# Reordering of TensorE statistics, spread and square-sum work inside each pipeline step, with matching VectorE order

A Trainium2 kernel in raw Bass, reviewed for correctness before it was run.

## The reference

~~~python
import numpy as np
import jax
import jax.numpy as jnp
def _softmax(x, axis=-1):
    return jax.nn.softmax(x, axis=axis)
def _gelu(x):
    return jax.nn.gelu(x, approximate=True)
def _silu(x):
    return jax.nn.silu(x)
def _sigmoid(x):
    return jax.nn.sigmoid(x)
def _layernorm(x, axis=-1, eps=1e-05):
    m = jnp.mean(x, axis=axis, keepdims=True)
    v = jnp.var(x, axis=axis, keepdims=True)
    return (x - m) / jnp.sqrt(v + eps)
def _scatter_add(tgt, idx, src, axis=0):
    return tgt.at[idx].add(src)
def _segment_sum(src, seg, n):
    return jax.ops.segment_sum(src, seg, n)
kernel_name = 'mk_metaformer_d1_conv_nchw128_r2_27ddea'
def setup_inputs(seed: int=0):
    np.random.seed(seed)
    _w = jnp.asarray
    def _rec_inputs():
        import jax
        import jax.numpy as jnp
        _gk = jax.random.key(seed)
        x = -7.109e-05 + 0.9999 * jax.random.normal(jax.random.fold_in(_gk, 1), (8, 64, 128, 128), jnp.float32)
        return x
    x = _rec_inputs()
    def _L0_conv_setup():
        import jax, jax.numpy as jnp
        import numpy as np
        C = 64
        GROUPS = 8
        EPS = 1e-05
        key = jax.random.key(seed)
        ks = jax.random.split(key, 7)
        x = jax.random.normal(ks[0], (8, C, 128, 128), dtype=jnp.float32)
        gn_w = jax.random.normal(ks[1], (C,), dtype=jnp.float32) * 0.02 + 1.0
        gn_b = jax.random.normal(ks[2], (C,), dtype=jnp.float32) * 0.02
        w1 = jax.random.normal(ks[3], (C, C), dtype=jnp.float32) * (1.0 / np.sqrt(C))
        b1 = jax.random.normal(ks[4], (C,), dtype=jnp.float32) * 0.02
        w2 = jax.random.normal(ks[5], (C, C), dtype=jnp.float32) * (1.0 / np.sqrt(C))
        b2 = jax.random.normal(ks[6], (C,), dtype=jnp.float32) * 0.02
        return {'x': x, 'gn_w': gn_w, 'gn_b': gn_b, 'w1': w1, 'b1': b1, 'w2': w2, 'b2': b2}
    _L0_conv_all = _L0_conv_setup()
    _L0_conv_in = {k: v for k, v in _L0_conv_all.items() if k in ('gn_w', 'gn_b', 'w1', 'b1', 'w2', 'b2')}
    del _L0_conv_all
    def _L0_ffn_setup():
        import jax, jax.numpy as jnp
        import numpy as np
        B, S, D, E, H, O, K = (256, 1024, 64, 32, 256, 64, 8)
        key = jax.random.key(seed)
        k0, k1, k2, k3 = jax.random.split(key, 4)
        x = jax.random.normal(k0, (B, S, D), dtype=jnp.float32)
        gate_w = jax.random.normal(k1, (E, D), dtype=jnp.float32) * (1.0 / np.sqrt(D))
        gate_b = jnp.zeros((E,), dtype=jnp.float32)
        weight1 = jax.random.uniform(k2, (E, D + 1, H), dtype=jnp.float32, minval=-1.0, maxval=1.0) * (1.0 / np.sqrt(D + 1))
        weight2 = jax.random.uniform(k3, (E, H + 1, O), dtype=jnp.float32, minval=-1.0, maxval=1.0) * (1.0 / np.sqrt(H + 1))
        return {'x': x, 'gate_w': gate_w, 'gate_b': gate_b, 'weight1': weight1, 'weight2': weight2}
    _L0_ffn_all = _L0_ffn_setup()
    _L0_ffn_in = {k: v for k, v in _L0_ffn_all.items() if k in ('gate_w', 'gate_b', 'weight1', 'weight2')}
    del _L0_ffn_all
    return {'x': x, 'L0_conv_gn_w': _L0_conv_in['gn_w'], 'L0_conv_gn_b': _L0_conv_in['gn_b'], 'L0_conv_w1': _L0_conv_in['w1'], 'L0_conv_b1': _L0_conv_in['b1'], 'L0_conv_w2': _L0_conv_in['w2'], 'L0_conv_b2': _L0_conv_in['b2'], 'L0_ffn_gate_w': _L0_ffn_in['gate_w'], 'L0_ffn_gate_b': _L0_ffn_in['gate_b'], 'L0_ffn_weight1': _L0_ffn_in['weight1'], 'L0_ffn_weight2': _L0_ffn_in['weight2']}
def reference(x, L0_conv_gn_w, L0_conv_gn_b, L0_conv_w1, L0_conv_b1, L0_conv_w2, L0_conv_b2, L0_ffn_gate_w, L0_ffn_gate_b, L0_ffn_weight1, L0_ffn_weight2):
    import jax
    import jax.numpy as jnp
    def _L0_conv_ref(x, gn_w, gn_b, w1, b1, w2, b2):
        import jax, jax.numpy as jnp
        import numpy as np
        C = 64
        GROUPS = 8
        EPS = 1e-05
        x_ifft = jnp.fft.ifft2(jnp.fft.fft2(x, axes=(-2, -1)), axes=(-2, -1)).real.astype(x.dtype)
        B, Ch, H, W = x_ifft.shape
        g = x_ifft.reshape(B, GROUPS, Ch // GROUPS, H, W)
        mean = g.mean(axis=(2, 3, 4), keepdims=True)
        var = g.var(axis=(2, 3, 4), keepdims=True)
        xn = ((g - mean) * jax.lax.rsqrt(var + EPS)).reshape(B, Ch, H, W)
        xn = xn * gn_w[None, :, None, None] + gn_b[None, :, None, None]
        h = jnp.einsum('oc,bchw->bohw', w1, xn) + b1[None, :, None, None]
        h = jax.nn.relu(h)
        ffn = jnp.einsum('oc,bchw->bohw', w2, h) + b2[None, :, None, None]
        return x_ifft + ffn
    def _L0_ffn_ref(x, gate_w, gate_b, weight1, weight2):
        import jax, jax.numpy as jnp
        import numpy as np
        B, S, D, E, H, O, K = (256, 1024, 64, 32, 256, 64, 8)
        Bn, Sn, Dn = x.shape
        logits = jnp.einsum('bsd,ed->bse', x, gate_w) + gate_b
        probs = jax.nn.softmax(logits, axis=1)
        vals, idx = jax.lax.top_k(probs.transpose(0, 2, 1), K)
        topv = vals.transpose(0, 2, 1)
        topi = idx.transpose(0, 2, 1)
        flat_idx = topi.reshape(Bn, K * E)
        gathered = jnp.take_along_axis(x, flat_idx[:, :, None], axis=1)
        gathered = gathered.reshape(Bn, K, E, Dn)
        pooled = jnp.einsum('bked,bke->bed', gathered, topv)
        ones = jnp.ones((E, Bn, 1), dtype=x.dtype)
        h = jnp.concatenate([pooled.transpose(1, 0, 2), ones], axis=-1)
        h = jax.nn.gelu(jnp.einsum('ebd,edh->ebh', h, weight1), approximate=False)
        h = jnp.concatenate([h, ones], axis=-1)
        out = jnp.einsum('ebh,eho->ebo', h, weight2)
        out = out.transpose(1, 0, 2)
        weighted = jnp.einsum('beo,bke->bkeo', out, topv).reshape(Bn, K * E, O)
        outputs = jnp.zeros((Bn, Sn, O), dtype=x.dtype)
        outputs = outputs.at[jnp.arange(Bn)[:, None], flat_idx].add(weighted)
        return outputs
    def _gn(v, G=32, eps=1e-05):
        B_, C_, H_, W_ = v.shape
        g = v.reshape(B_, G, C_ // G, H_, W_)
        m = jnp.mean(g, axis=(2, 3, 4), keepdims=True)
        s = jnp.var(g, axis=(2, 3, 4), keepdims=True)
        return ((g - m) / jnp.sqrt(s + eps)).reshape(v.shape)
    def _ln_c(v, eps=1e-06):
        m = jnp.mean(v, axis=1, keepdims=True)
        s = jnp.var(v, axis=1, keepdims=True)
        return (v - m) / jnp.sqrt(s + eps)
    def _ln_t(v, eps=1e-05):
        m = jnp.mean(v, axis=-1, keepdims=True)
        s = jnp.var(v, axis=-1, keepdims=True)
        return (v - m) / jnp.sqrt(s + eps)
    def _to_tokens(v):
        B_, C_, H_, W_ = v.shape
        return v.reshape(B_, C_, H_ * W_).transpose(0, 2, 1)
    def _from_tokens(t, like):
        B_, C_, H_, W_ = like.shape
        return t.transpose(0, 2, 1).reshape(B_, C_, H_, W_)
    x = x + _L0_conv_ref(_ln_c(x), L0_conv_gn_w, L0_conv_gn_b, L0_conv_w1, L0_conv_b1, L0_conv_w2, L0_conv_b2)
    t = _to_tokens(x)
    t = t + _L0_ffn_ref(_ln_t(t), L0_ffn_gate_w, L0_ffn_gate_b, L0_ffn_weight1, L0_ffn_weight2)
    x = _from_tokens(t, x)
    return x
_drawn_inputs = setup_inputs
def setup_inputs(seed=0):
    import zlib
    import numpy as np
    out = dict(_drawn_inputs(seed))
    spreads = {'L0_ffn_gate_b': (0.0, 0.8)}
    factors = {'L0_conv_gn_w': 7.238,
     'L0_conv_gn_b': 8.0,
     'L0_conv_b1': 21.524,
     'L0_conv_b2': 5.331,
     'L0_ffn_gate_w': 8.0,
     'L0_ffn_weight1': 8.0,
     'L0_ffn_weight2': 8.0}
    for name, (base, spread) in spreads.items():
        noise = np.random.default_rng([zlib.crc32(name.encode()), seed]).standard_normal(out[name].shape)
        drawn = base * np.exp(spread * noise) if base else spread * noise
        out[name] = jnp.asarray(drawn.astype(out[name].dtype))
    for name, factor in factors.items():
        out[name] = (out[name] * factor).astype(out[name].dtype)
    return out
~~~

## The kernel before

This version passed the check below.

Parts that the change does not touch are left out, as marked.

~~~python
from contextlib import ExitStack
import concourse.bass as bass
from concourse import mybir
F32 = mybir.dt.float32
F32R = mybir.dt.float32r
U32 = mybir.dt.uint32
ALU = mybir.AluOpType
ACT = mybir.ActivationFunctionType
AX = mybir.AxisListType
P = 128
C = 64
HALVES = 2
NB = 8
PIX = 128 * 128
HW = PIX // HALVES
CH = 512
SUB = 256
UN = 2 * CH
NU = HW // UN
NG = NU // 2
NE = 32
K = 8
HID = 256
EPS_C = 1e-6
EPS = 1e-5
GN_GROUP = 8
GATHERS = K * NE // P
PASSES = ((0, 6), (6, 8))
ADDS = ((0, 3), (3, 6), (6, 7), (7, 8))
SCATTERS = tuple((b, g) for b0 in (0, 3) for g in range(2) for b in range(b0, b0 + 3)) + ((6, 0), (7, 0), (6, 1), (7, 1))
PIECES = 4
PIECE = HW // 2 // PIECES
RING = 5
CAND = PIECES * K
MRG = 2 * CAND + PIECES
SQC = 3
C_JOBS = {(0, 0): 0, (0, 1): 1, (0, 2): 2, (1, 0): 3, (2, 0): 4, (2, 1): 5, (2, 2): 6, (3, 0): 7}
S_JOBS = {(4, 0): 0, (4, 1): 1, (4, 2): 2, (5, 0): 3, (5, 1): 4, (5, 2): 5, (6, 0): 6, (6, 1): 7}
L_JOBS = {(1, 1): 0, (1, 2): 1, (3, 1): 2, (3, 2): 3}
E_JOBS = {(7, 1): 0, (7, 2): 1}
M_JOB = (7, 0)
VALUES_AT = {1: 0, 2: 1, 3: 2, 4: 3}
PLACES_AT = {2: 0, 3: 1, 4: 2, 5: 3}
EXPLOG_AT = {3: 0, 4: 1, 5: 2, 6: 3}
LATE_ADDS = (6, 7)
DIAGS_AT, PAIR_AT, NORM_AT = (1, 2, 3), (2, 4, 5), (5, 6, 7)
def jobs_of(it):
    p1, tl = it + 1 < NB, 1 <= it <= NB
    jobs = {}
    if p1:
        jobs.update({at: ("C", k) for at, k in C_JOBS.items()})
        jobs.update({at: ("S", k) for at, k in S_JOBS.items()})
# ... lines 53 to 69 left out
def mean_count(n, k):
    return k // 2 + 1 if n == 0 else NG + 2 * (n - 1) + k // 4 + 1
def mk_metaformer_kernel(nc, x, gn_w, gn_b, w1T, b1, w2T, b2, gateT, gate_b, e_w1, e_w2, e_b2, *outs):
    ctx = ExitStack()
    with ctx:
        def sb(name, shape, dt=F32):
            return ctx.enter_context(nc.sbuf_tensor(name, shape, dt))
        def banks(name, n=1):
            return ctx.enter_context(nc.psum_tensor(name, [P, n * CH], F32))
        def sem(name):
            return ctx.enter_context(nc.semaphore(name))
# ... lines 81 to 170 left out
        h_banks, add_banks = (st1[:], pt, pd, pc), (lgp, st2[:])
        w_in, x_in = sem("w_in"), [sem(f"x_in{m}") for m in range(NG)]
        const_p, const_v, const_d, const_t = sem("const_p"), sem("const_v"), sem("const_d"), sem("const_t")
        sumx_done, mean_ready, mean_steps = sem("sumx_done"), sem("mean_ready"), sem("mean_steps")
# ... lines 175 to 200 left out
        pool_steps, const_steps = sem("pool_steps"), sem("const_steps")
        x_h = x.rearrange("b c (h m n) -> b h c m n", h=HALVES, m=NG)
        out_ts = [o.rearrange("(h u p t) c -> u p h (t c)", h=HALVES, u=NU, p=P) for o in outs]
        RSTD_STEPS, GN_STEPS, LN2_STEPS, TOP_STEPS, MRG_STEPS = 4, 7, 5, 13, 11
# ... lines 205 to 230 left out
        def _(sp):
            def load(b, m, slot):
                for h in range(HALVES):
                    sp.dma_start(xs[slot][C * h:C * h + C, 2 * UN * m:2 * UN * (m + 1)], x_h[b, h, :, m, :]).then_inc(x_in[m], 16)
            for m in range(NG):
                load(0, m, 0)
            for vec, src in enumerate((gn_w, gn_b, b1, b2)):
# ... lines 238 to 242 left out
            for h in range(HALVES):
# ... lines 244 to 246 left out
                sp.dma_start(gbd[r, NE * h:NE * h + NE], gateT).then_inc(w_in, 16)
            for m in range(NG):
                sp.wait_ge(sumx_done, m + 1)
                load(1, m, 1)
            def load_weights(part):
                e = slice(NE // 8 * part, NE // 8 * (part + 1))
                if part == 0:
                    sp.wait_ge(grp_done, 7 * NG)
                    sp.dma_start(eb2, e_b2).then_inc(ew_in, 16)
                sp.dma_start(ew1[:, e], e_w1[:, e]).then_inc(ew_in, 16)
# ... lines 257 to 260 left out
            def step(it, s):
                par, (b, u) = it % 2, (it, s - 1) if s else (it - 1, NU - 1)
                if b >= 0:
                    store(b, u)
                if it == NB - 1:
                    load_weights(s)
                if s == 0 and b >= 0 and it + 1 < NB:
                    sp.wait_ge(grp_done, NG * it)
                    sp.wait_ge(e_done, NU * it)
                    load(it + 1, NG - 1, 1 - par)
                if it + 2 < NB and s >= 3 and s % 2 == 1:
                    sp.wait_ge(grp_done, NG * it + (s - 3) // 2 + 1)
                    load(it + 2, (s - 3) // 2, par)
            for it in range(NB):
# ... lines 275 to 278 left out
        def _(pe):
# ... lines 280 to 310 left out
            def logits(b, par, u):
# ... lines 312 to 318 left out
                mm.then_inc(e_done, 1)
            def x1_sums(b, par, m):
                if m == 0:
                    wait(pe, var2_ready, b)
                if m == 2 and b == NB - 1:
                    pe.wait_ge(var2_ready, NB)
                pe.wait_ge(x1_done, NU * b + 2 * m + 2)
                sum_group(st2[:, 0:SUB], xs[par], m, NU, True)
            def x1_square_sums(b, m):
                pe.wait_ge(sqx_done, NU * b + 2 * m + 2)
                sum_group(st2[:, SUB:2 * SUB], sqx, m, 2, False).then_inc(grp_done, 1)
            def x_sums(n, m):
                if m == 0:
                    wait(pe, rstd_ready, n)
                pe.wait_ge(x_in[m], 32 * (n + 1))
                mm = sum_group(st1[:, 0:SUB], xs[n % 2], m, NU, True)
                if m % 2 == 1:
                    mm.then_inc(sumx_done, 1)
            def first_x_sums(m):
                pe.wait_ge(x_in[m], 32)
                wait(pe, mean_ready, m)
                sum_group(st2[:, 0:SUB], xs[0], m, NU, True).then_inc(sumx_done, 1)
            def xc_square_sums(n, m):
                pe.wait_ge(sqc_done, NU * n + 2 * m + 2)
                sum_group(st1[:, SUB:2 * SUB], sqc, m, SQC, n == 0).then_inc(sumsq_done, 1)
            def spread_at(it, at):
                if at in jobs_of(it):
                    spread_stat(it, *jobs_of(it)[at])
            def spread_stat(it, kind, k):
                n, t, out = it + 1, it - 1, bc
                if kind == "L" and k == 0:
                    pe.wait_ge(rstd2_ready, t + 1)
                if kind == "L" and k == 2 and it == NB - 1:
                    pe.wait_ge(eq_ready, 1)
                if kind == "E":
                    pe.wait_ge(rstd2_ready, NB + k // 2)
                if kind == "C":
                    pe.wait_ge(mean_ready, mean_count(n, k))
                    if n == 0:
                        pe.wait_ge(const_v, 2)
                if kind == "S" and k == 0:
                    pe.wait_ge(rstd_ready, n + 1)
                if it >= 0 and (kind, k) == jobs_of(it)[min(jobs_of(it))]:
                    pe.wait_ge(w1n_ready, 2 * min(it + 1, NB))
                if it < 0:
                    out = first_banks[k % 2]
                    wait(pe, bc_used, job_count(it, kind, k) - 2)
                else:
                    wait(pe, bc_used, job_count(it, kind, k) - 1)
                if kind == "M":
                    pe.wait_ge(cnd4_ready, k + 1)
                    if it == NB - 1:
                        pe.wait_ge(eq_ready, 3)
                    pe.matmul(mrg_p, fold[:].rearrange("p g e -> p (g e)"), cnd4[:].rearrange("p r c -> p (r c)"),
                              start=True, stop=True).then_inc(bc_filled, 1)
                    return
                if kind in ("L", "E"):
                    for h in range(2):
                        for w in range(2):
                            r, col = slice(C * w, C * w + C), P * (2 * k + h)
                            mm = pe.matmul(bc[:, CH * w + SUB * h:CH * w + SUB * h + SUB], spread2[r, col:col + P], rstd2_s[r, :],
                                           start=True, stop=True)
                    mm.then_inc(bc_filled, 1)
                    return
                for i in range(2):
                    for sl in range(2):
                        c, w = 2 * (k % 2) + sl, 2 * C * (2 * (k // 2) + i)
                        weights, stat = spread[32 * c:32 * c + 32, w:w + 2 * C], mean_s if kind == "C" else rstd_s
                        mm = pe.matmul(out[:, CH * sl + SUB * i:CH * sl + SUB * i + SUB], weights,
                                       stat[32 * c:32 * c + 32, :], start=True, stop=True)
                mm.then_inc(bc_filled, 1)
            def norm_sums(n):
                pe.wait_ge(gnred_ready, 2 * (n + 1))
                if n == 0:
                    pe.wait_ge(const_p, 2)
                    pe.wait_ge(w_in, 16 * 18)
                pe.matmul(gn_p, gsel[:], gs[:], start=True, stop=True).then_inc(gnps_done, 1)
            def norm_bias(n):
                pe.wait_ge(gnbias_ready, n + 1)
                pe.matmul(gnb_p, w1bd[:], gt[:, 7:8], start=True, stop=True).then_inc(gnps_done, 1)
            def step(it, s):
                par, n = it % 2, it + 1
                conv, p1 = it < NB, n < NB
                b, u = (it, s - 1) if s else (it - 1, NU - 1)
                if conv:
                    conv1(it, par, s)
                if b >= 0:
                    tokens(b, b % 2, u)
                if s == NU - 1 and p1:
                    norm_sums(n)
                if s != 4:
                    spread_at(it, (s, 0))
                if s == 0 and b >= 0:
                    x1_sums(b, b % 2, NG - 1)
                    x1_square_sums(b, NG - 1)
                if s == 1 and p1:
                    xc_square_sums(n, 0)
                if s == 2 and p1:
                    xc_square_sums(n, 1)
                if s in (2, 4, 6):
                    x1_sums(it, par, s // 2 - 1)
                if s in (3, 5, 7):
                    x1_square_sums(it, (s - 3) // 2)
                if s == 3 and p1:
                    xc_square_sums(n, 2)
                if conv:
                    conv2(it, s)
                if not p1 and s in PAIR_AT:
                    spread_pixels(PAIR_AT.index(s))
                if s == 4:
                    spread_at(it, (s, 0))
                else:
                    spread_at(it, (s, 1))
                if b >= 0:
                    logits(b, b % 2, u)
                if s == 4:
                    spread_at(it, (s, 1))
                if s == NU - 1 and p1:
                    norm_bias(n)
                if s in (0, 1) and p1:
                    x_sums(n, s + 2)
                if s == 3 and p1:
                    xc_square_sums(n, 3)
                if s in (4, 6) and n + 1 < NB:
                    x_sums(n + 1, s // 2 - 2)
                spread_at(it, (s, 2))
            def prologue():
                for m in range(NG):
                    first_x_sums(m)
                    for k in (2 * m, 2 * m + 1):
                        spread_stat(-1, "C", k)
                    if m >= 1:
                        xc_square_sums(0, m - 1)
                pe.wait_ge(w_in, 16 * 18)
                pe.matmul(lgp[:, 0:C], cen[:], gbd[:], start=True, stop=True).then_inc(const_t, 1)
                xc_square_sums(0, NG - 1)
                for k in range(NU):
                    spread_stat(-1, "S", k)
                x_sums(1, 0)
                norm_sums(0)
                x_sums(1, 1)
                norm_bias(0)
            def pool_rows(b0, b1):
                for b in range(b0, b1):
                    for g in range(GATHERS):
                        mm = pe.matmul(pc[0:C, NE * b:NE * b + NE], zs[:, b, g, :], esel[:],
                                       start=(g == 0), stop=(g == GATHERS - 1))
                mm.then_inc(pool_done, 1)
            def spread_pixels(p):
                pe.wait_ge(diag_ready, p + 1)
                pe.wait_ge(bc_used, job_count(7, "L", 1) if p == 0 else job_count(7, "L", 3) if p < 3 else job_count(8, "M", 7))
                wait(pe, eq_ready, p - 1)
                pe.matmul(bc_of[p % 2], ones[:], diags[p], start=True, stop=True).then_inc(pxr_done, 1)
            pe.wait_ge(const_v, 1)
            prologue()
            pe.wait_ge(const_v, 3)
            for it in range(NB):
                for s in range(NU):
                    step(it, s)
            def experts_in(p):
                pe.wait_ge(z_ready, p + 1)
                if p == 0:
                    pe.wait_ge(x1_done, NU * NB)
                pool_rows(*PASSES[p])
            def experts_up(p):
                pe.wait_ge(pooled_ready, p + 1)
                if p == 0:
                    pe.wait_ge(ebias_ready, 1)
                    pe.wait_ge(lcopy_done, NU * NB)
                for e in range(NE):
                    grp, slot = e // 4, e % 4
                    mm = pe.matmul(h_banks[grp // 2][32 * slot:32 * slot + 32, HID * (grp % 2):HID * (grp % 2) + HID],
                                   pool_f[:, NB * e:NB * e + 32], ew1[:, e, :], start=True, stop=True, skip_group_check=True)
                    if e % 8 == 7:
                        mm.then_inc(l1_done, 1)
            def experts_turn(p):
                for i in range(4):
                    pe.wait_ge(gelu_done, 4 * p + i + 1)
                    for k in range(4):
                        mm = pe.transpose(h_banks[i][:, P * k:P * k + P], hg[:, CH * i + P * k:CH * i + P * k + P], ident[:])
                    mm.then_inc(t2_done, 1)
            def experts_down(p):
                pe.wait_ge(ht_ready, 4 * p + 4)
                for e in range(0, NE, 2):
                    for k in range(2):
                        for par in range(2):
                            col = 32 * (2 * (e // 4) + k) + NB * ((e + par) % 4)
                            mm = pe.matmul(pd[C * par:C * par + C, NB * (e // 2):NB * (e // 2) + NB], ew2[:, e + par, k, :],
                                           ht[:, col:col + NB], start=(k == 0), stop=(k == 1), skip_group_check=True)
                mm.then_inc(l2_done, 1)
            def expert_rows(p):
                b0, b1 = PASSES[p]
                pe.wait_ge(eo_ready, p + 1)
                for b in range(b0, b1):
                    mm = pe.matmul(pt[:, C * (b - b0):C * (b - b0) + C], eot[:, P * b:P * b + P], id2[:], start=True, stop=True)
                mm.then_inc(ob_done, 1)
            def add_rows(i):
                pe.wait_ge(z_done, i // 2 + 1)
                pe.wait_ge(eq_ready, 3 + i // 2)
                if i < 2:
                    pe.wait_ge(lcopy_done, NU * NB)
                else:
                    pe.wait_ge(row_ready, i - 1)
                for b in range(*ADDS[i]):
                    for g in range(GATHERS):
                        col = GATHERS * C * (b - ADDS[i][0]) + C * g
# ... lines 525 to 528 left out
            tokens(NB - 1, 1, NU - 1)
            x1_sums(NB - 1, 1, NG - 1)
            experts_in(0)
            pe.wait_ge(ew_in, 16 * 17)
            for h in range(HALVES):
                mm = pe.matmul(pd[C * h:C * h + C, 0:NE], eb2, ident[0:NE, 0:NE], start=True, stop=True)
            mm.then_inc(pex_done, 1)
            x1_square_sums(NB - 1, NG - 1)
            logits(NB - 1, 1, NU - 1)
            experts_up(0)
# ... lines 539 to 555 left out
        def _(act):
# ... lines 557 to 583 left out
            def square_x1(b, par, u):
                act.wait_ge(x1_done, NU * b + u + 1)
                wait(act, grp_done, NG * b + u // 2)
                nc.scalar.activation(unit(sqx, u, 2), unit(xs[par], u), ACT.Square).then_inc(sqx_done, 1)
            def square_at(it, at):
                if at in jobs_of(it):
                    square_stat(it, *jobs_of(it)[at])
            def square_stat(it, kind, k):
                n = it + 1
                if kind == "C":
                    used(act, it, kind, k)
                    wait(act, sumsq_done, NG * n + (k - 1) // 2 if k >= SQC else NG * n)
                    nc.scalar.activation(unit(sqc, k, SQC), unit(us[n % 2], k), ACT.Square).then_inc(sqc_done, 1)
                if kind == "S":
# ... lines 598 to 607 left out
            def ln2_mean_square(f):
                act.wait_ge(grp_done, NG * (f + 1) if f < NB - 1 else NG * (NB - 1) + 2 * (f - NB + 2))
                nc.scalar.activation(ta[:], st2[:, 0:SUB], ACT.Square).then_inc(msq_done, 1)
            def ln2_rsqrt(t):
# ... lines 612 to 618 left out
            def ln1_rsqrt(n):
                act.wait_ge(sumsq_done, NG * (n + 1))
                if n == 0:
                    act.wait_ge(const_v, 2)
# ... lines 623 to 628 left out
            def step(it, s):
                par, n, t = it % 2, it + 1, it - 1
                p1 = n < NB
                b, u = (it, s - 1) if s else (it - 1, NU - 1)
                if s == 0 and b >= 0:
                    square_x1(b, b % 2, u)
                if s == 4 and p1:
                    ln1_rsqrt(n)
                relu(it, par, s)
                if s >= 1:
                    square_at(it, (s - 1, 2))
                if t >= 0 and s in EXPLOG_AT:
                    explog(t, EXPLOG_AT[s])
                if s == 6 and not p1:
                    ln2_rsqrt(NB - 1)
                if b >= 0:
                    token_copy(b, u)
                if s == NU - 1 and p1:
                    norm_rsqrt(n)
                if s == 0 and it >= 2:
# ... lines 649 to 652 left out
                if s == 0 and b >= 0:
                    ln2_mean_square(b)
                if s == 5 and not p1:
                    ln2_mean_square(NB - 1)
                if b >= 0:
# ... lines 658 to 660 left out
                square_at(it, (s, 1))
                if not p1 and s == NORM_AT[1]:
                    token_rsqrt(0, 0, 6)
            nc.scalar.preload_act_table_set("natural_log_exp_and_others")
# ... lines 665 to 694 left out
        def _(dve):
            def use_at(it, at):
                if at in jobs_of(it):
                    use_spread(it, *jobs_of(it)[at])
            def use_spread(it, kind, k):
                n, t = it + 1, it - 1
                stat = first_banks[k % 2] if it < 0 else bc
                dve.wait_ge(bc_filled, job_count(it, kind, k))
                if kind == "M":
# ... lines 704 to 711 left out
                elif kind == "C":
                    ins = nc.vector.tensor_tensor(unit(us[n % 2], k), unit(xs[n % 2], k), stat[:], ALU.subtract)
                else:
                    ins = nc.vector.tensor_tensor_reduce(unit(us[n % 2], k), unit(us[n % 2], k), stat[:], 1.0, 0.0,
                                                         ALU.mult, ALU.add, gsum[:, k:k + 1])
# ... lines 717 to 723 left out
            def mean(n, k):
                stat, count = st2 if n == 0 else st1, mean_count(n, k)
                link = Steps(dve, mean_steps, count - 1)
                dve.wait_ge(sumx_done, count)
# ... lines 728 to 754 left out
            def norm_weights(n):
# ... lines 756 to 764 left out
                assert link.n == GN_STEPS * (n + 1), link.n
            def norm_bias(n):
                nxt = n % 2
                dve.wait_ge(gnps_done, 2 * n + 2)
                nc.vector.tensor_tensor(b1n[:, nxt:nxt + 1], vecs[:, 2:3], gnb_p, ALU.subtract).then_inc(w1n_ready, 1)
            ln2 = Steps(dve, ln2_steps, 0)
            def ln2_variance(f):
                link = ln2
                dve.wait_ge(msq_done, f + 1)
                var = st2[:, SUB:2 * SUB] if f < NB - 1 else v2[:]
                link(nc.vector.scalar_tensor_tensor(out=var, in0=st2[:, SUB:2 * SUB], scalar=EPS, in1=ta[:],
                                                    op0=ALU.add, op1=ALU.subtract))
                nc.vector.tensor_scalar(v2[:], var, EPS, None, ALU.max).then_inc(var2_ready, 1)
            def ln2_rstd(f):
# ... lines 779 to 783 left out
                nc.vector.scalar_tensor_tensor(out=rstd2_s[:], in0=hi[:].bitcast(F32), scalar=second[:], in1=tb[:],
                                               op0=ALU.mult, op1=ALU.add).then_inc(rstd2_ready, 1)
                assert link.n == LN2_STEPS * (f + 1), link.n
            def top_values(t, i):
                link = Steps(dve, top_steps, TOP_STEPS * t + 2 * i)
                dve.wait_ge(bc_used, scaled(t, i))
                link(nc.vector.max(cnd[:, K * i:K * i + K], piece(t, i)))
            def top_places(t, i):
                link = Steps(dve, top_steps, TOP_STEPS * t + 2 * i + 1)
                link(nc.vector.max_index(top_i[:, K * i:K * i + K], cnd[:, K * i:K * i + K], piece(t, i)))
                nc.vector.tensor_scalar(nmax[:, i:i + 1], cnd[:, K * i:K * i + 1], -1.0, None, ALU.mult).then_inc(top_ready, 1)
            def candidates(t):
                link = Steps(dve, top_steps, TOP_STEPS * t + 2 * PIECES)
                pix = cnd[:, CAND:2 * CAND]
                link(nc.vector.tensor_scalar(top_hi[:], top_i[:], 0xFFFFFE00, None, ALU.bitwise_and))
                link(nc.vector.scalar_tensor_tensor(out=pix, in0=top_i[:], scalar=rowoff[:], in1=top_hi[:],
                                                    op0=ALU.add, op1=ALU.add))
                link(nc.vector.tensor_scalar(top_hi[:], top_i[:], SUB, None, ALU.bitwise_and))
                link(nc.vector.scalar_tensor_tensor(out=pix, in0=top_hi[:], scalar=float(HW // SUB - 1), in1=pix,
                                                    op0=ALU.mult, op1=ALU.add))
                link(nc.vector.tensor_tensor(pix, pix, pixbase[:], ALU.add))
                assert link.n + 2 * PIECES == TOP_STEPS, link.n
                dve.wait_ge(expl_done, PIECES * (t + 1))
                nc.vector.tensor_tensor(cnd4[:], cnd[:].unsqueeze(1).broadcast_to([P, 4, MRG]),
                                        kmask[:].unsqueeze(2).broadcast_to([P, 4, MRG]), ALU.mult).then_inc(cnd4_ready, 1)
            def merge_pixels(it, m):
                link = Steps(dve, mrg_steps, MRG_STEPS * m)
                used(dve, it, "M", m)
                cpix = mrg[:, :, 0:CAND]
                link(nc.vector.max(fval, cval[:]))
                link(nc.vector.max_index(fpos[:], fval, cval[:]))
                link(nc.vector.tensor_copy(fposf, fpos[:]))
                link(nc.vector.tensor_tensor(gbm[:, 0:1], fval[:, 0:1], gate_bias[:], ALU.add))
                link(nc.vector.tensor_tensor(mine[:], best[:].rearrange("p (a k) -> p a k", k=4),
                                             kmask[:].unsqueeze(1).broadcast_to([P, 2 * GATHERS, 4]), ALU.mult))
                link(nc.vector.tensor_reduce(pick[:], mine[:], AX.X, ALU.add))
                nc.vector.tensor_tensor(gbm[:, 1:2], gate_bias[:], gbm[:, 0:1], ALU.subtract).then_inc(bias_ready, 1)
                for f in range(GATHERS):
                    ins = nc.vector.scalar_tensor_tensor(out=onehot[:, f], in0=iota[:], scalar=pick[:, GATHERS + f:GATHERS + f + 1],
                                                         in1=cpix, op0=ALU.is_equal, op1=ALU.mult)
                link(ins)
                link(nc.vector.tensor_reduce(pxf[:], onehot.rearrange("p f r k -> p f (r k)"), AX.X, ALU.add))
                nc.vector.tensor_copy(idx_all[:, m, :], pxf[:]).then_inc(idx_out, 1)
                nc.vector.tensor_copy(px_all[:, m, :], pxf[:])
                return link
            def merge_values(m, link):
                dve.wait_ge(tval_done, 2 * (m + 1))
                link(nc.vector.tensor_tensor(djunk[:], dexp[:], mrg[:, :, CAND:], ALU.mult))
                link(nc.vector.tensor_reduce(gbm[:, 2:3], djunk[:].rearrange("p r k -> p (r k)"), AX.X, ALU.add))
                link(nc.vector.reciprocal(gbm[:, 3:4], gbm[:, 2:3]))
                nc.vector.tensor_scalar(tv_all[:, m, :], tval[:], gbm[:, 3:4], None, ALU.mult).then_inc(idx_ready, 1)
                assert link.n == MRG_STEPS, link.n
            merging = {}
            def step(it, s):
                par, n, t = it % 2, it + 1, it - 1
                p1 = n < NB
                if s == NU - 1 and p1:
                    norm_reduce(n)
                    if n + 1 < NB:
                        mean(n + 1, 0)
                    norm_variance(n)
                if s == 1 and t >= 0:
                    ln2_rstd(t)
                use_at(it, (s, 0))
                if s == NU - 1 and p1:
                    norm_weights(n)
                x1(it, par, s)
                if s == NU - 1 and p1:
                    norm_bias(n)
                if s == 0 and t >= 0:
                    ln2_variance(t)
                if not p1 and s in PAIR_AT:
                    equal_pixels(PAIR_AT.index(s))
                use_at(it, (s, 1))
                if s == 1 and p1:
                    mean(n, 4)
                if s == 6 and not p1:
                    ln2_rstd(NB - 1)
                if t >= 0 and s in PLACES_AT:
                    top_places(t, PLACES_AT[s])
                use_at(it, (s, 2))
                if s == 0 and it >= 2:
                    merge_values(it - 2, merging.pop(it - 2))
                if s == 3 and p1:
                    rstd(n)
                if t >= 0 and s in VALUES_AT:
                    top_values(t, VALUES_AT[s])
                if s == 5 and not p1:
                    ln2_variance(NB - 1)
                if s == 6 and t >= 0:
                    candidates(t)
                if s == NU - 1 and t >= 0:
                    merging[t] = merge_pixels(it, t)
                if not p1:
                    if s == 1:
                        nc.vector.memset(ones[:], 1.0)
                    if s in DIAGS_AT:
                        diagonals(DIAGS_AT.index(s))
                    if s in NORM_AT:
                        token_norm(0, 0, 6, (NORM_AT.index(s),))
            lns = Steps(dve, ln_steps, 0)
            def token_norm(part, b0, b1, stages=(0, 1, 2)):
                n0, n1 = GATHERS * b0, GATHERS * b1
                shape = [P, n1 - n0, C]
                r = rows_all.rearrange("p b g c -> p (b g) c")[:, n0:n1]
                zz = zs.rearrange("p b g c -> p (b g) c")[:, n0:n1]
                q = zsq[part][:, 0:(n1 - n0) * C].rearrange("p (n c) -> p n c", c=C)
                mean, var, y, a, rs, ws = (tr[:, i, n0:n1] for i in range(6))
                if 0 in stages:
                    dve.wait_ge(rows_in[part], 16 * GATHERS * (b1 - b0))
                    lns(nc.vector.tensor_reduce(mean, r, AX.X, ALU.add))
                    lns(nc.vector.tensor_scalar(mean, mean, 1.0 / C, None, ALU.mult))
                    lns(nc.vector.tensor_tensor(zz, r, mean.unsqueeze(2).broadcast_to(shape), ALU.subtract))
                if 1 in stages:
                    lns(nc.vector.tensor_tensor(q, zz, zz, ALU.mult))
                    lns(nc.vector.tensor_reduce(var, q, AX.X, ALU.add))
                    nc.vector.tensor_scalar(var, var, 1.0 / C, EPS, ALU.mult, ALU.add).then_inc(rvar_ready, 1)
                if 2 in stages:
                    dve.wait_ge(ry_ready, part + 1)
                    newton(lns, var, y, a, 0.0)
                    lns(nc.vector.scalar_tensor_tensor(out=rs, in0=a, scalar=1.5, in1=y, op0=ALU.add, op1=ALU.mult))
                    lns(nc.vector.tensor_tensor(ws, rs, tv_all[:, b0:b1].rearrange("p b g -> p (b g)"), ALU.mult))
                    nc.vector.tensor_tensor(zz, zz, ws.unsqueeze(2).broadcast_to(shape), ALU.mult).then_inc(z_ready, 1)
            def diagonals(p):
                dve.wait_ge(idx_ready, 2 * p + 2)
                pairs = px_all[:, 2 * p:2 * p + 2, :].rearrange("p b g -> p (b g)")
                shape = [P, 2 * GATHERS, P]
                nc.vector.tensor_tensor(diags[p].rearrange("p (n i) -> p n i", i=P), ident[:].unsqueeze(1).broadcast_to(shape),
                                        pairs.unsqueeze(2).broadcast_to(shape), ALU.mult).then_inc(diag_ready, 1)
            def equal_pixels(p):
                dve.wait_ge(pxr_done, p + 1)
                for i, b in enumerate((2 * p, 2 * p + 1)):
                    for f in range(GATHERS):
                        ins = nc.vector.tensor_scalar(eq[:, b, f, :], bc_of[p % 2][:, SUB * i:SUB * i + SUB],
                                                      px_all[:, b, f:f + 1], None, ALU.is_equal)
                ins.then_inc(eq_ready, 1)
                dve.wait_ge(eq_ready, p + 1)
            cs = Steps(dve, const_steps, 0)
            nc.vector.memset(w1bd[:], 0.0)
            nc.vector.memset(w2bd[:], 0.0)
            nc.vector.memset(gbd[:], 0.0).then_inc(const_d, 1)
            for r in range(4):
                nc.vector.memset(rowoff[32 * r:32 * r + 32, :], float(SUB * r))
            nc.vector.memset(gt[:, 10:11], EPS_C)
            cs(nc.vector.memset(stat_w[:], 0.0))
            sw = stat_w[:].rearrange("p q m -> p (q m)")
            for h in range(HALVES):
                for d in range(2):
                    ins = nc.vector.memset(sw[C * h:C * h + C, h + 16 * d:h + 16 * d + 34 * 7 + 1:34], 1.0 / C)
            ins.then_inc(const_v, 1)
            dve.wait_ge(const_p, 1)
            for q in range(4):
                r = slice(32 * q, 32 * q + 32)
                lo, up = (ident[r, 32 * q + 16 * i:32 * q + 16 * (i + 1)] for i in range(2))
                nc.vector.tensor_tensor(tb[r, 0:16], lo, up, ALU.add)
                cs(nc.vector.tensor_reduce(tb[r, 16:17], up, AX.X, ALU.add))
            nc.vector.tensor_copy(spread[:].rearrange("p (r y) -> p r y", y=C), tb[:, 0:16].unsqueeze(2).broadcast_to([P, 16, C]))
            for q in range(4):
                r = slice(32 * q, 32 * q + 32)
                for k in range(PIECES):
                    both = spread2[r, 2 * P * k:2 * P * (k + 1)].rearrange("p (h sl b e) -> p sl h b e", h=2, sl=2, b=2)
                    picked = tb[r, 4 * k:4 * k + 4].rearrange("p (b h) -> p h b", b=2).unsqueeze(3).broadcast_to([32, 2, 2, NE])
                    nc.vector.tensor_copy(both[:, q % 2], picked)
                    nc.vector.tensor_scalar(both[:, 1 - q % 2], picked, 0.0, None, ALU.mult)
            nc.vector.tensor_scalar(second[:], tb[:, 16:17], -1.0, None, ALU.mult)
            nc.vector.tensor_reduce(kmask[:], ident[:].rearrange("p (k e) -> p k e", k=4), AX.X, ALU.add)
            cs(nc.vector.tensor_reduce(esel[:], ident[:].rearrange("p (k e) -> p e k", k=4), AX.X, ALU.add))
# ... lines 951 to 970 left out
            norm_weights(0)
            norm_bias(0)
            mean(1, 0)
            for it in range(NB):
                for s in range(NU):
                    step(it, s)
            def pooled(p):
                b0, b1 = PASSES[p]
                dve.wait_ge(pool_done, p + 1)
                if p == 0:
                    dve.wait_ge(zero_ready, 1)
                else:
                    dve.wait_ge(l1_done, 4)
                nc.vector.tensor_copy(pool_f[0:C, 0:NE * NB].rearrange("c (e b) -> c b e", b=NB)[:, b0:b1],
# ... lines 985 to 1015 left out
            nc.vector.tensor_copy(eb2t, pd[:, 0:NE]).then_inc(ebias_ready, 1)
            top_values(7, 0)
            top_places(7, 0)
            ln2_variance(NB)
            top_values(7, 1)
            ln2_rstd(NB)
            top_places(7, 1)
# ... lines 1023 to 1025 left out
            for i in (2, 3):
                top_values(7, i)
                top_places(7, i)
            turned(0)
# ... lines 1030 to 1104 left out
def kernel(x, L0_conv_gn_w, L0_conv_gn_b, L0_conv_w1, L0_conv_b1, L0_conv_w2, L0_conv_b2,
# ... lines 1106 to 1121 left out
    for name, a in ins.items():
        a = np.ascontiguousarray(a)
        arrays[f"in_{name}"] = a
        args.append(nc.dram_tensor(f"in_{name}", a.shape, mybir.dt.from_np(a.dtype), kind="ExternalInput").ap())
    names = [f"out_rows{b}" for b in range(NB)]
    for name in names:
        args.append(nc.dram_tensor(name, (PIX, C), F32, kind="ExternalOutput").ap())
# ... lines 1129 to 1133 left out
~~~

## The change

The change reorders the software-pipelined step so that in-order TensorE does not sit on waits whose operands arrive late. The third spread job of a step moves behind the next step's `conv1`. The centred-square sums of steps 1, 2 and 3 that `xc_square_sums(n, s - 1)` issues move ahead of the step's first spread, and the x1 sums of step 2 and the x1 square sums move behind `conv2` and `logits`. VectorE runs `top_values` and `rstd` before consuming the third spread, so it has work while TensorE fills `bc`.

~~~diff
--- before.py
+++ after.py
@@ -401,48 +401,47 @@
                 conv, p1 = it < NB, n < NB
                 b, u = (it, s - 1) if s else (it - 1, NU - 1)
                 if conv:
                     conv1(it, par, s)
+                if s:
+                    spread_at(it, (s - 1, 2))
                 if b >= 0:
                     tokens(b, b % 2, u)
                 if s == NU - 1 and p1:
                     norm_sums(n)
+                if s == 0 and b >= 0:
+                    x1_sums(b, b % 2, NG - 1)
+                if s in (1, 2, 3) and p1:
+                    xc_square_sums(n, s - 1)
+                if s in (4, 6):
+                    x1_sums(it, par, s // 2 - 1)
                 if s != 4:
                     spread_at(it, (s, 0))
-                if s == 0 and b >= 0:
-                    x1_sums(b, b % 2, NG - 1)
-                    x1_square_sums(b, NG - 1)
-                if s == 1 and p1:
-                    xc_square_sums(n, 0)
-                if s == 2 and p1:
-                    xc_square_sums(n, 1)
-                if s in (2, 4, 6):
-                    x1_sums(it, par, s // 2 - 1)
-                if s in (3, 5, 7):
-                    x1_square_sums(it, (s - 3) // 2)
-                if s == 3 and p1:
-                    xc_square_sums(n, 2)
                 if conv:
                     conv2(it, s)
                 if not p1 and s in PAIR_AT:
                     spread_pixels(PAIR_AT.index(s))
-                if s == 4:
-                    spread_at(it, (s, 0))
-                else:
-                    spread_at(it, (s, 1))
+                spread_at(it, (s, 0 if s == 4 else 1))
                 if b >= 0:
                     logits(b, b % 2, u)
+                if s == NU - 1 and p1:
+                    norm_bias(n)
+                if s == 3 and p1:
+                    xc_square_sums(n, 3)
+                if s == 0 and b >= 0:
+                    x1_square_sums(b, NG - 1)
+                if s == 2:
+                    x1_sums(it, par, 0)
+                if s in (3, 5, 7):
+                    x1_square_sums(it, (s - 3) // 2)
+                if s in (0, 1) and p1:
+                    x_sums(n, s + 2)
+                if s in (4, 6) and n + 1 < NB:
+                    x_sums(n + 1, s // 2 - 2)
                 if s == 4:
                     spread_at(it, (s, 1))
-                if s == NU - 1 and p1:
-                    norm_bias(n)
-                if s in (0, 1) and p1:
-                    x_sums(n, s + 2)
-                if s == 3 and p1:
-                    xc_square_sums(n, 3)
-                if s in (4, 6) and n + 1 < NB:
-                    x_sums(n + 1, s // 2 - 2)
-                spread_at(it, (s, 2))
+                if s == NU - 1:
+                    spread_at(it, (s, 2))
             def prologue():
                 for m in range(NG):
                     first_x_sums(m)
                     for k in (2 * m, 2 * m + 1):
@@ -860,15 +859,15 @@
                 if s == 6 and not p1:
                     ln2_rstd(NB - 1)
                 if t >= 0 and s in PLACES_AT:
                     top_places(t, PLACES_AT[s])
-                use_at(it, (s, 2))
                 if s == 0 and it >= 2:
                     merge_values(it - 2, merging.pop(it - 2))
+                if t >= 0 and s in VALUES_AT:
+                    top_values(t, VALUES_AT[s])
                 if s == 3 and p1:
                     rstd(n)
-                if t >= 0 and s in VALUES_AT:
-                    top_values(t, VALUES_AT[s])
+                use_at(it, (s, 2))
                 if s == 5 and not p1:
                     ln2_variance(NB - 1)
                 if s == 6 and t >= 0:
                     candidates(t)
~~~

## The check

The check is the build for the chip, then a run in the instruction-level simulator with its race detector on. The run must end, and the outputs must be finite and agree with the reference within bounds. The ways it can end:

A. it passes
B. a data race: two accesses to the same memory (SBUF, PSUM or DRAM) that nothing orders, a PSUM bank conflict among them
C. a semaphore race: a wait that different increments can meet, or an increment or clear that is not ordered with a wait and can change what the wait sees
D. deadlock or hang: instructions wait on each other for ever, whether the build finds the cycle, the simulator stops, or the run times out
E. NaN or inf turns up in an output or on the way
F. wrong values: finite, but they differ from the reference by more than the check allows
G. a read of memory that was never written or still holds another tile's data, or an access out of bounds
H. the build refuses the kernel: no space, an operand or instruction that the hardware rules do not allow, or a check of the builder such as low-precision accumulation
I. the chip stops the program with an error

## The review, before the run

**`bc` ring.** TensorE now issues (s-1,2) after `conv1(s)`, then (s,0) and (s,1); step 7 issues its own (7,2). The job order is still ascending, so `bc_filled` and `bc_used` counts keep their meaning. VectorE consumes in the same order. Before step 7, `use_at(s,2)` now also needs `conv1(s+1)` beforehand, which depends on earlier x1/relu work. No cycle found.

**VectorE reorder.** `top_values(t,i)` waits `scaled(t,i)`. Assuming that names piece i's own L job, pieces 0..3 are scaled at (1,1), (1,2), (3,1), (3,2) and read at s = 1, 2, 3, 4. Each scaling still precedes its read. `rstd(n)` before `use_at(3,2)` needs `ln1_rsqrt`, which needs `xc_square_sums(n, 3)`. TensorE issues that in step 3, ahead of spread (3,2).

**`st2`.** The order stays sums 3, squares 3, sums 0, squares 0, and so on. `x1_sums` m=0 still waits `var2_ready`, and m=2 of the last image still waits `NB`. At s=0 the squares come after `logits`. `ln2_mean_square` waits `grp_done`, and nothing TensorE needs before those squares sits behind it. Safe.

**Loads into `xs`.** The step-0 load waits both `grp_done` and `e_done`, so swapping `logits` and the squares is harmless. The other loads of the steps wait for a later `grp_done`. Safe.

**`sqc` ring of 3.** Squares k=3, 5, 7 need sums 0, 1, 2, issued in steps 1, 2, 3 before the matching spreads. Counts agree.

**Step 3, deadlock suspicion.** `xc_square_sums(n, 3)` now precedes `x1_square_sums(it, 0)`. ScalarE's `square_x1(it,2)` waits for the latter through `grp_done`. If ScalarE issued `square_x1(it,2)` before the square of job (3,0), the two engines would block each other. Those ScalarE lines are not shown; the square of (3,0) coming first is the more natural order.

**`st1`, least trust.** One 2 KiB bank holds x sums in columns 0..255 and centred-square sums in 256..511, over all four quadrants. VectorE's `mean(n, 4)` reads `st1` in step 1, after `use_at(1,1)`. It starts once `x_sums(n, 3)`, late in TensorE step 1, raises `sumx_done`. The next TensorE write to that bank is `xc_square_sums(n, 1)` in step 2.

Before the change, `spread_at(it, (2,0))` ran first. That is C job 4, whose `pe.wait_ge(mean_ready, mean_count(n, k))` covers `mean(n, 4)`. The square-sum matmuls were therefore ordered behind the read.

Now `if s in (1, 2, 3) and p1: xc_square_sums(n, s - 1)` precedes the spread. What TensorE waits for between `x_sums(n, 3)` and that write:
- `conv1(2)` and `tokens(it,1)`: as far as shown, x1 unit 1, which VectorE finishes before `mean(n, 4)`, plus ScalarE copies.
- spread (1,2), an L job present only for it ≥ 1: `bc_used` of (1,1), also before `mean(n, 4)`.
- `sqc_done >= NU*n + 4`: squares of jobs (0,2) and (1,0), whose VectorE inputs also come earlier.

None follows `mean(n, 4)`. VectorE may read columns 0..255 while TensorE writes columns 256..511 of the same bank and quadrants. The Trainium skill's PSUM page says such access collides even at disjoint columns and must be guarded by bank × quadrant. It recurs for it = 0..6.

The neighbours are closed. For s=1, `mean(n, 0)` was awaited by spread (0,0). For s=3, `mean(n, 4)` was awaited by spread (2,0) a step earlier. `x_sums(n, 2)` still follows spread (0,0), and `x_sums(n+1, 0)` waits `rstd_ready`.

**Values, shapes.** No operand, shape or arithmetic changes, and the accumulation order per bank is unchanged, so `has_written` behaviour is the same. If the `st1` overlap is not reported, the numbers should match.

Chances: A 27, B 57, C 2, D 10, E 1, F 1, G 1, H 1, I 0.

Forecast: B

## The result

The version failed with a data race.

~~~text
PsumBankConflict: PSUM bank conflict (core 0): PE WRITE(st1) and the earlier DVE READ(st1) both use PSUM bank 6, partitions 0-31, and nothing orders them: the earlier instruction is DVE instruction #127 and engine PE is only synchronized with DVE instructions through #125. Two engines may not access one 2048-byte PSUM bank within the same 32-partition quadrant at the same time, reads included and whether or not their bytes overlap (here partitions 0-127 on DVE and 0-31 on PE): the bank is one single-ported RAM per partition and the hardware does not arbitrate. On trn2 the NEFF runs to completion and NRT reports TRAINIUM_NC_ERROR_TYPE_PSUM_COLLISION (NRT_EXEC_COMPLETED_WITH_ERR, code 1004), a colliding read can return corrupted data and a colliding Activation or DVE write is mostly dropped; measured for every pairing of a PE write, an Activation read or write and a DVE read or write in one block, clean across quadrants and across banks. Order the two with a semaphore wait, or put them on different banks. (neuron-cc's scheduler fences such pairs, in a pass concourse does not run; Tile serializes the accesses to each PSUM bank.)
Prior Instruction I-6280 : DVE TensorScalarPtr wait:S[bc_used]>=20 out=[dt.float32r@mean_s_set:[[256, 128], [1, 256]]] in=[dt.float32@hi_set:[[256, 128], [1, 256]], dt.float32@second_set:[[1, 128], [1, 1]], dt.float32@st1_set:[[512, 128], [1, 256]]] op0=AluOpType.mult reverse0=False op1=AluOpType.add reverse1=False apply_transpose=False is_tensor_scalar_addr=False is_scalar_tensor_tensor=True is_tensor_tensor_scan=False negate_second_output=False  update:S[mean_ready]++1
Current Instruction I-623 :  PE Matmult wait:S[sqc_done]>=12 out=[dt.float32@st1_set+256:[[512, 32], [1, 256]]] in=[dt.float32@sqc_set+2048:[[3072, 128], [1, 256]], dt.float32@stat_w_set+64:[[256, 128], [1, 32]]] start_tensor_calc=False stop_tensor_calc=True tile_size=(128, 32) tile_position=(0, 0) 
~~~

## The repair

A later version passed the same check. Against the failing version:

~~~diff
--- before.py
+++ after.py
@@ -334,18 +334,20 @@
                 mm = sum_group(st1[:, 0:SUB], xs[n % 2], m, NU, True)
                 if m % 2 == 1:
                     mm.then_inc(sumx_done, 1)
             def first_x_sums(m):
                 pe.wait_ge(x_in[m], 32)
                 wait(pe, mean_ready, m)
                 sum_group(st2[:, 0:SUB], xs[0], m, NU, True).then_inc(sumx_done, 1)
             def xc_square_sums(n, m):
                 pe.wait_ge(sqc_done, NU * n + 2 * m + 2)
+                if m == 1 and n > 0:
+                    pe.wait_ge(mean_ready, mean_count(n, 4))
                 sum_group(st1[:, SUB:2 * SUB], sqc, m, SQC, n == 0).then_inc(sumsq_done, 1)
             def spread_at(it, at):
                 if at in jobs_of(it):
                     spread_stat(it, *jobs_of(it)[at])
             def spread_stat(it, kind, k):
                 n, t, out = it + 1, it - 1, bc
                 if kind == "L" and k == 0:
                     pe.wait_ge(rstd2_ready, t + 1)
                 if kind == "L" and k == 2 and it == NB - 1:
~~~

## Why

In the pipelined steps `st1` is one PSUM bank with two uses: `x_sums` writes columns 0..255 through `st1[:, 0:SUB]`, and `xc_square_sums` writes columns 256..511 through `st1[:, SUB:2 * SUB]`. For n > 0, `mean` reads the first half on VectorE (`stat, count = st2 if n == 0 else st1`). Byte ranges never meet, but bank and partitions do, so each write needs to be ordered against the read.

Before the change, that order came from a wait placed for another purpose. In step 2, `spread_at(it, (s, 0))` ran first. Job (2, 0) is C job 4, and `spread_stat` holds `pe.wait_ge(mean_ready, mean_count(n, k))`. That wait exists because the spread reads `mean_s`, but it also held back everything behind it on TensorE, including `xc_square_sums(n, 1)`. The change puts `if s in (1, 2, 3) and p1: xc_square_sums(n, s - 1)` ahead of that spread. The square sums of step 2 then lose the guard.

The message fixes the trip. NU is 8 and the PE wait is `sqc_done` >= 12. With `NU * n + 2 * m + 2` that gives n = 1, m = 1, so it = 0, step 2. The DVE instruction writes `mean_s`, reads `st1` columns 0..255 and increments `mean_ready`. Its wait `bc_used` >= 20 fits 16 prologue jobs plus the four jobs (0,0), (0,1), (0,2), (1,0) of it = 0. That is `mean(1, 4)`, called at `if s == 1 and p1:`. It raises `mean_ready` to `mean_count(1, 4)` = 4 + 0 + 1 + 1 = 6.

In code order on VectorE, step 1 consumes job (1,0), runs `x1` for unit 1, then runs `mean(n, 4)`. TensorE in step 2 waits, as far as the printed lines show, for x1 data and for `sqc_done`, and both depend on VectorE work that precedes the mean. The tool agrees: PE is synchronized through DVE #125, while the read is #127.

The repair adds, inside `xc_square_sums`:

`if m == 1 and n > 0:`
`    pe.wait_ge(mean_ready, mean_count(n, 4))`

This is a real cure. `mean_ready` is incremented by the reading instruction itself, so its completion now precedes the matmul. The wait adds no cycle: `mean(n, 4)` needs `x_sums(n, 3)`, issued in TensorE step 1, and VectorE work that comes earlier.

The condition is as narrow as the hazard. For n = 0 the means read `st2`. For m = 0, spread (0,0) has already waited for `mean(n, 0)`, and TensorE refills the x-sum half with `x_sums(n, 2)` and `x_sums(n, 3)`. For m = 2 and 3, `mean(n, 4)` has already been awaited in step 2.

Everything else in the change survives the repair, and the repaired version passes. That covers the later third spread, the moved x1 sums, square sums and `norm_bias`, and the VectorE order of `top_values`, `rstd` and `use_at(it, (s, 2))`. None of it causes this fault.

The run names one trip. The same order holds for it = 1..6: there spread (1,2) waits only for job (1,1), which VectorE consumes before the mean. Those trips were not run to a report. Restoring `xc_square_sums(n, 1)` behind spread (2,0) should also work (not run). The lines inside `mean` are left out, so whether DVE #126 also reads `st1` is not settled.

## On a chip

It can do harm. The Trainium skill's PSUM page reports that a TensorE write and a VectorE read in one bank and quadrant collide even at disjoint columns, that the run ends with status 1004, and that colliding reads mostly return wrong data; here that would be the mean used to centre the next image. Whether the two accesses overlap in time on a given run is not shown.

## The review in hindsight

The review named the fault and its letter. The deciding step was to ask what wait the square-sum matmuls lost, rather than only whether job counts still matched: "The square-sum matmuls were therefore ordered behind the read." It then listed what TensorE still waits for in step 2 and found that, as far as the lines are printed, none follows `mean(n, 4)`. Its `sqc_done >= NU*n + 4` is the tool's 12 for n = 1.

It also closed the neighbouring steps s = 1 and s = 3, and the repair confirms this by guarding only m = 1. Its deadlock suspicion in step 3 rested on ScalarE lines that are left out; the repaired version keeps that order and passes. There is no real flaw in the argument.

## What to carry to other kernels

When work on an in-order engine is moved ahead of other work, list the waits it used to stand behind, and ask what else each of them ordered besides its own operand. For PSUM, check by bank and quadrant: two halves of one bank with disjoint columns, in the same quadrants, still need a wait between TensorE's write and another engine's read. If a moved instruction relied on a neighbour's wait, give it its own wait on the semaphore that the conflicting reader increments on completion, at the count that this read reaches, and check that the new wait closes no cycle.
